# Normalised convolutional channel attention over 8x8 windows, gated, projected, with residual

A Trainium2 kernel in raw Bass, and a series of changes to it. Each change is traced through the code, then its result is given.

The kernel treats four images as two pairs of 128 partitions and walks 16 bands of 16 rows, with four steps of four window columns per band, 64 steps in all. The tensor engine builds the merged depthwise weights, then computes the channel mixing and depthwise products of later bands between the scores, gates, transposes and projections of the current step. The vector engine takes the statistics, normalises windows and does the softmax sums, gating and residual, while the scalar engine evacuates PSUM and applies Exp, Gelu and Sqrt; the sync queue issues most of the loads and every store. The last four steps use 32-wide head blocks in place of 64-wide ones. Every hand-over between engines is ordered by explicit counting semaphores such as `masked`, `gate_biased`, `mixed_ready` and `out_ready`.

## The inputs

The reference program's inputs, by name, type and shape:

~~~text
x: float32 [4, 64, 128, 128]
L0_conv_w_qkv: float32 [192, 64]
L0_conv_b_qkv: float32 [192]
L0_conv_w_dw: float32 [192, 1, 3, 3]
L0_conv_b_dw: float32 [192]
L0_conv_temperature: float32 [4, 1, 1]
L0_conv_w_mlp: float32 [64, 64]
L0_conv_b_mlp: float32 [64]
L0_conv_w_proj: float32 [64, 64]
L0_conv_b_proj: float32 [64]
~~~

## The kernel

This version passes the check below.

~~~python
from contextlib import ExitStack
import numpy as np
import concourse.bass as bass
from concourse import mybir
ALU = mybir.AluOpType
ACT = mybir.ActivationFunctionType
F32 = mybir.dt.float32
AX_X = mybir.AxisListType.X
B, C, H, W = 4, 64, 128, 128
HEADS, WS = 4, 8
HW = WS * WS
QKV = 3 * C
P = 2 * C
PAIRS = B // 2
TAPS = 9
EPS = 1e-5
BAND = 2 * WS
BANDS = H // BAND
CHUNKS = PAIRS * BANDS
COLS = W // WS
HALF = C // 2
NW = 4 * COLS
BATCH = 4
BATCHES = COLS // BATCH
STEPS = CHUNKS * BATCHES
TAIL = STEPS - BATCHES
PATCH = WS + 2
NPATCH = PATCH * PATCH
EDGES = 9
K = NPATCH + EDGES
FIXED = NPATCH + 3
TOP = FIXED + 3
PIECE = 12
PIECES = QKV // PIECE
WIDE = 2 * BATCH
STAT_ROWS = 512 // W
STATS = H // STAT_ROWS
SPLIT = 16
GATES = 3
LOOKS = (2, 2, 1, 1)
NEG = -3.0e38
TAP_ROWS = 32
PX = 2
TILES = P // TAP_ROWS
BUILDS = HW // (PX * TILES)
def band_of(n):
    return n if n < BANDS else CHUNKS - 1 - n
def rows_used(n):
    return TOP if band_of(n) == 0 else K if band_of(n) == BANDS - 1 else FIXED
def units():
    order = [("mean", 0), ("var", 0)]
    order += [("dw", 0, v) for v in range(3 * HALF // SPLIT)]
    for i in range(STEPS):
        order += fillers(i)
    return {name: at for at, name in enumerate(order)}
def fillers(i):
    n, a = i // BATCHES + 1, i % BATCHES
    if n == CHUNKS:
        return []
    if a < 2:
        fill = [("mix", n, g) for g in range(8 * a, 8 * a + 8)]
    else:
        fill = [("dw", n, v) for v in range(3 * (a - 2), 3 * (a - 2) + 3)]
    if (n, a) == (BANDS - 1, 0):
        fill += [("mean", 1)]
    if (n, a) == (BANDS - 1, 1):
        fill += [("var", 1)]
    return fill
def gates_in(i):
    return (0, 1) if i == 0 else (i + 1, i + 2) if i % 2 and i + 2 < STEPS else ()
def gelus_in(i):
    a = i % BATCHES
    return (0, 1) if i == 0 else (i, i + 1) if a == 2 else gates_in(i) if a == 3 else ()
def looks_until(i):
    return min(i // BATCHES * sum(LOOKS) + sum(LOOKS[:i % BATCHES]), STATS)
def build(nc, x, taps, hot, edges, weights, out):
    with ExitStack() as ctx:
        def sb(name, shape, dt=F32):
            return ctx.enter_context(nc.sbuf_tensor(name, shape, dt))
        def psum(name, shape):
            return ctx.enter_context(nc.psum_tensor(name, shape, F32))
        def sem(name):
            return ctx.enter_context(nc.semaphore(name))
        z = sb("z", [P, QKV, NW])
        dw = sb("dw", [P, QKV, HW])
        qkv = sb("qkv", [P, 2, 3, NW, HALF])
        staged = sb("staged", [P, 2, BAND, W])
        T = sb("T", [P, BAND + 2, W + 2])
        patches = sb("patches", [P, 2, COLS, NPATCH])
        seen = sb("seen", [P, 2, STAT_ROWS, W])
        scores = sb("scores", [P, WIDE, C])
        probs_t = sb("probs_t", [P, WIDE, C])
        v_t = sb("v_t", [P, BATCH * P])
        gate = sb("gate", [P, GATES, 2, BATCH, HW])
        neg_max = sb("neg_max", [P, WIDE])
        total = sb("total", [P, WIDE])
        inv_total = sb("inv_total", [P, WIDE])
        stats = sb("stats", [P, STATS, 6])
        mean_var = sb("mean_var", [P, 2])
        small = sb("small", [P, 8])
        head_mask = sb("head_mask", [P, HALF])
        zeros = sb("zeros", [P, 2 * (BAND + 2)])
        norm = sb("norm", [P, PAIRS, 2])
        sizes = (P, P, HW, 2 * P, QKV, C, HW, 1)
        consts = sb("consts", [P, sum(sizes)])
        at = [sum(sizes[:n]) for n in range(len(sizes) + 1)]
        ident, group_mean, mlp, proj, w1, other_head, b_mlp, b_proj = (
            consts[:, at[n]:at[n + 1]] for n in range(len(sizes)))
        tap_w = sb("tap_w", [P, 3, QKV])
        hot_b = patches[:].rearrange("p b w k -> p (b w k)")[:, 0:BUILDS * PX * K].rearrange("p (x k) -> p x k", k=K)
        loaded = qkv[:].rearrange("p a k w c -> p (a k w c)").rearrange("p (r w) -> p r w", w=W)
        first = [loaded[:, n * BAND:(n + 1) * BAND] for n in range(6)] + [staged[:, n] for n in range(2)]
        unit_ps = psum("unit_ps", [P, 4, 512])
        rest_ps = psum("rest_ps", [P, 4, 512])
        banks = [unit_ps, rest_ps]
        work = [unit_ps[:, 0:2], unit_ps[:, 2:4]]
        quarter = [half[:, 2 * m:2 * m + 2] for half in banks for m in range(2)]
        pair_ps = rest_ps[:, 0:2]
        turn_ps, proj_ps = pair_ps[:, 0], pair_ps[:, 1]
        score_ps = rest_ps[:, 2:4]
        gate_ps = score_ps[:, :, BATCH * C:]
        x_in = [sem(f"x_in{n}") for n in range(BANDS)]
        x_last = sem("x_last")
        consts_in = sem("consts_in")
        taps_in = sem("taps_in")
        hot_in = sem("hot_in")
        edges_in = sem("edges_in")
        t_in = sem("t_in")
        seen_in = [sem("seen_in0"), sem("seen_in1")]
        staged_in = [sem("staged_in0"), sem("staged_in1")]
        stored = [sem("stored0"), sem("stored1")]
        zeroed = sem("zeroed")
        taps_ready = sem("taps_ready")
        full = [sem("full0"), sem("full1")]
        free = [sem("free0"), sem("free1")]
        first_full = [sem(f"first_full{m}") for m in range(4)]
        first_free = [sem(f"first_free{m}") for m in range(4)]
        half_ready = sem("half_ready")
        chain = sem("chain")
        built = sem("built")
        dw_ready = sem("dw_ready")
        first_copied = sem("first_copied")
        aggregated = sem("aggregated")
        centred = sem("centred")
        deviated = sem("deviated")
        seen_done = sem("seen_done")
        patches_ready = sem("patches_ready")
        gate_done = sem("gate_done")
        scores_done = sem("scores_done")
        v_t_done = sem("v_t_done")
        mix_done = sem("mix_done")
        proj_done = sem("proj_done")
        masked = sem("masked")
        max_ready = sem("max_ready")
        shifted = sem("shifted")
        exp_ready = sem("exp_ready")
        total_ready = sem("total_ready")
        inv_ready = sem("inv_ready")
        probs_ready = sem("probs_ready")
        probs_t_ready = sem("probs_t_ready")
        v_t_ready = sem("v_t_ready")
        gate_biased = sem("gate_biased")
        gate_ready = sem("gate_ready")
        table_loaded = sem("table_loaded")
        mixed_ready = sem("mixed_ready")
        out_ready = sem("out_ready")
        narrow_scores = scores[:].rearrange("p w d -> p (w d)")[:, 0:WIDE * HALF].rearrange("p (w d) -> p w d", d=HALF)
        narrow_probs_t = probs_t[:].rearrange("p w d -> p (w d)")[:, 0:WIDE * HALF].rearrange("p (w d) -> p w d", d=HALF)
        def scores_of(i):
            return narrow_scores if i >= TAIL else scores[:]
        def probs_of(i):
            return narrow_probs_t if i >= TAIL else probs_t[:]
        number = units()
        halves = x.rearrange("(j b) c h w -> j (b c) h w", j=PAIRS)
        bands = out.rearrange("(j b) c h w -> j (b c) h w", j=PAIRS)
        def wait_full(engine, unit):
            engine.wait_ge(full[number[unit] % 2], number[unit] // 2 + 1)
        def wait_free(engine, unit):
            engine.wait_ge(free[number[unit] % 2], number[unit] // 2 + 1)
        def buffer(unit):
            return number[unit] % 2
        def band_rows(n):
            top = band_of(n) * BAND - 1
            return max(top, 0), min(top + BAND + 2, H), max(-top, 0)
        def evacuate_first(engine, copy, g):
            engine.wait_ge(first_full[g % 4], g // 4 + 1)
            copy(z[0:NPATCH, :, 4 * g:4 * g + 4].rearrange("p c (b t) -> p c b t", t=2),
                 quarter[g % 4][0:NPATCH, :, 0:2 * QKV].rearrange("p t (b c) -> p c b t", b=2)
                 ).then_inc(first_free[g % 4], 1)
        def evacuate_mix(engine, copy, n, g):
            unit = ("mix", n, g)
            wait_full(engine, unit)
            copy(z[0:NPATCH, :, 4 * g:4 * g + 4].rearrange("p c (b t) -> p c b t", t=2),
                 work[buffer(unit)][0:NPATCH, :, 0:2 * QKV].rearrange("p t (b c) -> p c b t", b=2)
                 ).then_inc(free[buffer(unit)], 1)
        def evacuate_dw(engine, copy, n, v):
            unit = ("dw", n, v)
            if n > 1:
                engine.wait_ge(v_t_done, (n - 1) * BATCHES)
            wait_full(engine, unit)
            kind, at = kind_of(v)
            copy(qkv[:, n % 2, kind, :, at:at + SPLIT],
                 work[buffer(unit)][:].rearrange("p a (c w) -> p w (a c)", w=NW)
                 ).then_inc(free[buffer(unit)], 1)
        def kind_of(v):
            return (2, 0, 1)[v // (HALF // SPLIT)], v % (HALF // SPLIT) * SPLIT
        block = ctx.enter_context(nc.Block())
        @block.sync
        def _(sp):
            def load_t(n):
                sp.wait_ge(patches_ready, n)
                lo, hi, to = band_rows(n)
                sp.dma_start(T[:, to:to + hi - lo, 1:1 + W], halves[n // BANDS, :, lo:hi, :]).then_inc(t_in, 16)
            def prefill(n):
                if n < 2:
                    sp.wait_ge(seen_done, 2 * BANDS)
                else:
                    sp.wait_ge(stored[n % 2], (n // 2) * 16)
                rows = slice(band_of(n) * BAND, (band_of(n) + 1) * BAND)
                sp.dma_start(staged[:, n % 2], halves[n // BANDS, :, rows, :]).then_inc(staged_in[n % 2], 16)
            def load_seen(i):
                for p in range(looks_until(i), looks_until(i + 1)):
                    if p >= 2:
                        sp.wait_ge(seen_done, 2 * BANDS + p - 1)
                    rows = slice(p * STAT_ROWS, (p + 1) * STAT_ROWS)
                    sp.dma_start(seen[:, p % 2], halves[1, :, rows, :]).then_inc(seen_in[p % 2], 16)
            def top_rows(which, p):
                wait_full(sp, ("dw", which * BANDS, 5))
                piece = slice(p * PIECE * NW, (p + 1) * PIECE * NW)
                sp.dma_start(z[FIXED:TOP].rearrange("p c w -> p (c w)")[:, piece],
                             edges[EDGES + 3 * which:EDGES + 3 * which + 3, piece]).then_inc(edges_in, 16)
            def store(n):
                sp.wait_ge(out_ready, (n + 1) * BATCHES)
                rows = slice(band_of(n) * BAND, (band_of(n) + 1) * BAND)
                sp.dma_start(bands[n // BANDS, :, rows, :], staged[:, n % 2]).then_inc(stored[n % 2], 16)
            for n in range(BANDS - 1):
                sp.dma_start(first[n], halves[0, :, n * BAND:(n + 1) * BAND, :]).then_inc(x_in[n], 16)
            sp.dma_start(first[-1][:, 0:BAND // 2], halves[0, :, H - BAND:H - BAND // 2, :]).then_inc(x_in[-1], 16)
            sp.dma_start(first[-1][:, BAND // 2:], halves[0, :, H - BAND // 2:, :]).then_inc(x_last, 16)
            sp.wait_ge(x_last, 16)
            sp.dma_start(z[NPATCH:K].rearrange("p c w -> p (c w)"), edges[0:EDGES]).then_inc(edges_in, 16)
            prefill(0)
            prefill(1)
            load_t(1)
            load_seen(0)
            for n in range(CHUNKS):
                if n + 2 < CHUNKS:
                    load_t(n + 2)
                if n:
                    store(n - 1)
                load_seen(BATCHES * n + 1)
                if n and n + 1 < CHUNKS:
                    prefill(n + 1)
                load_seen(BATCHES * n + 2)
                load_seen(BATCHES * n + 3)
                load_seen(BATCHES * n + 4)
                if 0 < n % BANDS < 5:
                    for p in range(4):
                        top_rows(n // BANDS, 4 * (n % BANDS - 1) + p)
            last = CHUNKS - 1
            for a in range(BATCHES):
                sp.wait_ge(out_ready, last * BATCHES + a + 1)
                columns = slice(a * BATCH * WS, (a + 1) * BATCH * WS)
                sp.dma_start(bands[PAIRS - 1, :, 0:BAND, columns],
                             staged[:, last % 2, :, columns]).then_inc(stored[last % 2], 16)
            sp.wait_ge(stored[0], 16 * (CHUNKS // 2))
            sp.wait_ge(stored[1], 16 * (CHUNKS // 2 - 1 + BATCHES))
        @block.gpsimd
        def _(pool):
            nc.gpsimd.memset(zeros[:], 0.0).then_inc(zeroed, 1)
        @block.scalar
        def _(act):
            act.dma_start(tap_w[:], taps).then_inc(taps_in, 16)
            act.dma_start(hot_b, hot).then_inc(hot_in, 16)
            act.dma_start(consts[:], weights).then_inc(consts_in, 16)
            def copy(to, of):
                return nc.scalar.activation(to, of, ACT.Copy)
            def evacuate_build(m):
                act.wait_ge(built, m + 1)
                px = PX * TILES
                copy(dw[0:K, :, m * px:(m + 1) * px].rearrange("p c (r x) -> p c r x", x=PX),
                     banks[m % 2][0:K, :, 0:PX * QKV].rearrange("p r (x c) -> p c r x", x=PX)).then_inc(dw_ready, 1)
            def deviation(pair):
                wait_free(act, ("var", pair))
                nc.scalar.activation(small[:, 3:4], small[:, 2:3], ACT.Sqrt).then_inc(deviated, 1)
            def exponent(i):
                act.wait_ge(shifted, i + 1)
                nc.scalar.activation(scores_of(i), scores_of(i), ACT.Exp).then_inc(exp_ready, 1)
            def v_up(i):
                act.wait_ge(v_t_done, i + 1)
                if i:
                    act.wait_ge(mix_done, i)
                nc.scalar.activation(v_t[:], turn_ps, ACT.Copy).then_inc(v_t_ready, 1)
            def gelu(j):
                act.wait_ge(gate_biased, j + 1)
                nc.scalar.activation(gate[:, j % GATES], gate[:, j % GATES], ACT.Gelu).then_inc(gate_ready, 1)
            def exp_table(k):
                if k:
                    act.wait_ge(table_loaded, k)
                nc.scalar.activation(small[:, 7:8], zeros[:, 0:1], ACT.Exp).then_inc(table_loaded, 1)
            for m in range(BUILDS):
                evacuate_build(m)
            act.wait_ge(zeroed, 1)
            nc.scalar.activation(small[:, 6:7], zeros[:, 0:1], ACT.Sqrt)
            act.wait_ge(x_in[0], 16)
            act.wait_ge(x_in[1], 16)
            copy(T[:, 1:, 1:1 + W], loaded[:, 0:BAND + 1]).then_inc(first_copied, 1)
            deviation(0)
            exp_table(0)
            for g in range(0, COLS, 2):
                evacuate_first(act, copy, g)
            for v in range(0, 6, 2):
                evacuate_dw(act, copy, 0, v)
            tables = 1
            for i in range(TAIL):
                n, a = i // BATCHES + 1, i % BATCHES
                more = n < CHUNKS
                if a < 2:
                    if more:
                        evacuate_mix(act, copy, n, 8 * a)
                        evacuate_mix(act, copy, n, 8 * a + 1)
                    exponent(i)
                    v_up(i)
                    if more:
                        for g in range(8 * a + 2, 8 * a + 6):
                            evacuate_mix(act, copy, n, g)
                if a == 2:
                    v_up(i)
                    exponent(i)
                    if more:
                        evacuate_dw(act, copy, n, 0)
                if a == 3:
                    exponent(i)
                    if more:
                        evacuate_dw(act, copy, n, 3)
                    v_up(i)
                if (n, a) == (BANDS - 1, 2):
                    deviation(1)
                now = gelus_in(i)
                for j in now:
                    gelu(j)
                    if more and a == 3 and j == now[0]:
                        evacuate_dw(act, copy, n, 4)
                if more and a == 3:
                    evacuate_dw(act, copy, n, 5)
                if now:
                    exp_table(tables)
                    tables += 1
                if more and a == 2:
                    evacuate_dw(act, copy, n, 2)
                if more and a < 2:
                    evacuate_mix(act, copy, n, 8 * a + 6)
                    evacuate_mix(act, copy, n, 8 * a + 7)
            for i in range(TAIL, STEPS):
                exponent(i)
                for j in gelus_in(i):
                    gelu(j)
                v_up(i)
                if gelus_in(i):
                    exp_table(tables)
        @block.vector
        def _(dve):
            links = [0]
            def copy(to, of):
                return nc.vector.tensor_copy(to, of)
            def link(ins):
                links[0] += 1
                ins.then_inc(chain, 1)
                dve.wait_ge(chain, links[0])
            def aggregate(pair):
                dve.wait_ge(seen_done, 2 * BANDS + pair * STATS)
                nc.vector.bn_aggr(mean_var[:], stats[:].rearrange("p n k -> p (n k)")).then_inc(aggregated, 1)
            def centre(pair):
                unit = ("mean", pair)
                wait_full(dve, unit)
                mean = norm[:, pair, 0:1]
                nc.vector.tensor_copy(mean, work[buffer(unit)][:, 0, 0:1]).then_inc(free[buffer(unit)], 1)
                wait_free(dve, unit)
                link(nc.vector.tensor_tensor(small[:, 0:1], mean_var[:, 0:1], mean, ALU.subtract))
                nc.vector.scalar_tensor_tensor(small[:, 1:2], small[:, 0:1], small[:, 0:1], mean_var[:, 1:2],
                                               op0=ALU.mult, op1=ALU.add).then_inc(centred, 1)
            def variance(pair):
                unit = ("var", pair)
                wait_full(dve, unit)
                nc.vector.tensor_scalar(small[:, 2:3], work[buffer(unit)][:, 0, 0:1], EPS, None,
                                        ALU.add).then_inc(free[buffer(unit)], 1)
            def normaliser(pair):
                dve.wait_ge(deviated, pair + 1)
                link(nc.vector.reciprocal(small[:, 4:5], small[:, 3:4]))
                link(nc.vector.scalar_tensor_tensor(small[:, 5:6], small[:, 4:5], small[:, 4:5], small[:, 2:3],
                                                    op0=ALU.mult, op1=ALU.mult))
                link(nc.vector.tensor_scalar(small[:, 5:6], small[:, 5:6], -0.5, 1.5, ALU.mult, ALU.add))
                link(nc.vector.tensor_tensor(norm[:, pair, 1:2], small[:, 4:5], small[:, 5:6], ALU.mult))
            def pad(edge, pair):
                size = edge.shape[1] * edge.shape[2]
                over = zeros[:, 0:size] if size <= 2 * (BAND + 2) else zeros[:, 0:1].to_broadcast([P, size])
                over = over.rearrange("p (r c) -> p r c", r=edge.shape[1])
                link(nc.vector.tensor_scalar(edge, over, norm[:, pair, 0:1], None, ALU.add))
            def pads(n):
                pair, band = n // BANDS, band_of(n)
                if n:
                    dve.wait_ge(t_in, n * 16)
                else:
                    dve.wait_ge(zeroed, 1)
                    dve.wait_ge(first_copied, 1)
                    dve.wait_ge(built, BUILDS)
                if n % BANDS == 0:
                    pad(T[:, :, 0:W + 2:W + 1], pair)
                if band == 0:
                    pad(T[:, 0:1, :], pair)
                if band == BANDS - 1:
                    pad(T[:, BAND + 1:, :], pair)
                if n == 1:
                    dve.wait_ge(first_full[3], COLS // 4)
                if n > 1:
                    wait_full(dve, ("mix", n - 1, COLS - 1))
            def normalise(n, b, at=0, size=COLS):
                pair = n // BANDS
                rows = T[:, b * WS:b * WS + PATCH, at * WS:]
                line = rows.ap[1][0]
                windows = bass.AP(rows.tensor, rows.offset, [rows.ap[0], [WS, size], [line, PATCH], [1, PATCH]])
                last = nc.vector.tensor_scalar(patches[:, b, at:at + size].rearrange("p w (r c) -> p w r c", r=PATCH),
                                               windows, norm[:, pair, 0:1], norm[:, pair, 1:2], ALU.subtract, ALU.mult)
                if b == 1:
                    last.then_inc(patches_ready if at + size == COLS else half_ready, 1)
            def look(p):
                dve.wait_ge(seen_in[p % 2], (p // 2 + 1) * 16)
                nc.vector.bn_stats(stats[:, p], seen[:, p % 2]).then_inc(seen_done, 1)
            def mix(i):
                dve.wait_ge(mix_done, i + 1)
                dve.wait_ge(gate_ready, i + 1)
                held = gate[:, i % GATES].rearrange("p b g y -> p b (g y)")
                nc.vector.tensor_tensor(held, pair_ps[:, :, 0:BATCH * HW], held, ALU.mult).then_inc(mixed_ready, 1)
            def scores_up(i):
                dve.wait_ge(scores_done, i + 1)
                if i:
                    dve.wait_ge(probs_t_ready, i)
                here = scores_of(i)
                size, mask = (HALF, head_mask[:]) if i >= TAIL else (C, other_head)
                over = [P, 2, BATCH, size]
                nc.vector.tensor_tensor(here.rearrange("p (h g) d -> p h g d", h=2),
                                        score_ps[:, :, 0:BATCH * size].rearrange("p h (g d) -> p h g d", d=size),
                                        mask.unsqueeze(1).unsqueeze(1).to_broadcast(over),
                                        ALU.add).then_inc(masked, 1)
                dve.wait_ge(masked, i + 1)
                nc.vector.tensor_reduce(neg_max[:], here, AX_X, ALU.max, negate=True).then_inc(max_ready, 1)
                dve.wait_ge(max_ready, i + 1)
                nc.vector.tensor_tensor(here, here, neg_max[:].unsqueeze(2).to_broadcast([P, WIDE, size]),
                                        ALU.add).then_inc(shifted, 1)
            def gate_up(j):
                dve.wait_ge(gate_done, j + 1)
                if j >= GATES:
                    dve.wait_ge(proj_done, j - GATES + 1)
                nc.vector.tensor_tensor(
                    gate[:, j % GATES], gate_ps.rearrange("p b (g y) -> p b g y", y=HW),
                    b_mlp.unsqueeze(1).unsqueeze(1).to_broadcast([P, 2, BATCH, HW]), ALU.add).then_inc(gate_biased, 1)
            def divide(i):
                dve.wait_ge(exp_ready, i + 1)
                here = scores_of(i)
                nc.vector.tensor_reduce(total[:], here, AX_X, ALU.add).then_inc(total_ready, 1)
                dve.wait_ge(total_ready, i + 1)
                nc.vector.reciprocal(inv_total[:], total[:]).then_inc(inv_ready, 1)
                dve.wait_ge(inv_ready, i + 1)
                nc.vector.tensor_tensor(here, here, inv_total[:].unsqueeze(2).to_broadcast([P, WIDE, here.shape[2]]),
                                        ALU.mult).then_inc(probs_ready, 1)
            def turn(i):
                dve.wait_ge(probs_ready, i + 1)
                if i:
                    dve.wait_ge(mix_done, i)
                nc.vector.transpose(probs_of(i).rearrange("p w d -> p (w d)"),
                                    scores_of(i).rearrange("p w d -> p (w d)")).then_inc(probs_t_ready, 1)
            def residual(i):
                n, a = i // BATCHES, i % BATCHES
                dve.wait_ge(proj_done, i + 1)
                dve.wait_ge(staged_in[n % 2], (n // 2 + 1) * 16)
                to = staged[:, n % 2, :, a * BATCH * WS:(a + 1) * BATCH * WS]
                nc.vector.scalar_tensor_tensor(to, proj_ps.rearrange("p (r c) -> p r c", r=BAND),
                                               b_proj, to, op0=ALU.add, op1=ALU.add).then_inc(out_ready, 1)
            dve.wait_ge(taps_in, 16)
            wide = tap_w
            nc.vector.tensor_tensor(wide[:, 0], wide[:, 0], wide[:, 1], ALU.mult).then_inc(taps_ready, 1)
            dve.wait_ge(taps_ready, 1)
            nc.vector.tensor_tensor(wide[:, 0], wide[:, 0], wide[:, 2], ALU.mult).then_inc(taps_ready, 1)
            for n in range(BANDS):
                dve.wait_ge(x_in[n], 16)
                for r in range(BAND // STAT_ROWS):
                    if n == BANDS - 1 and r == BAND // STAT_ROWS // 2:
                        dve.wait_ge(x_last, 16)
                    last = nc.vector.bn_stats(stats[:, n * (BAND // STAT_ROWS) + r],
                                              first[n][:, r * STAT_ROWS:(r + 1) * STAT_ROWS])
                last.then_inc(seen_done, 2)
            dve.wait_ge(consts_in, 16)
            link(nc.vector.tensor_tensor(head_mask[:], other_head[:, 0:HALF], other_head[:, HALF:], ALU.max))
            aggregate(0)
            centre(0)
            pads(0)
            variance(0)
            normaliser(0)
            for at in (0, COLS // 2):
                for b in range(2):
                    normalise(0, b, at, COLS // 2)
            for g in range(1, COLS, 2):
                evacuate_first(dve, copy, g)
            pads(1)
            normalise(1, 0)
            normalise(1, 1)
            for v in range(1, 6, 2):
                evacuate_dw(dve, copy, 0, v)
            for i in range(STEPS):
                n, a = i // BATCHES + 1, i % BATCHES
                if i:
                    mix(i - 1)
                if i == TAIL:
                    break
                if (n, a) == (BANDS - 1, 1):
                    centre(1)
                if (n, a) == (BANDS - 1, 2):
                    variance(1)
                scores_up(i)
                now = gates_in(i)
                if now:
                    gate_up(now[0])
                elif i:
                    residual(i - 1)
                divide(i)
                turn(i)
                if now:
                    if i:
                        residual(i - 1)
                    gate_up(now[1])
                if n < CHUNKS and a == 2:
                    evacuate_dw(dve, copy, n, 1)
                if (n, a) == (BANDS - 1, 2):
                    normaliser(1)
                if a == 2 and n + 1 < CHUNKS:
                    pads(n + 1)
                    normalise(n + 1, 0)
                if a == 3 and n + 1 < CHUNKS:
                    normalise(n + 1, 1)
                for p in range(looks_until(i), looks_until(i + 1)):
                    look(p)
                if looks_until(i) < STATS <= looks_until(i + 1):
                    aggregate(1)
            scores_up(TAIL)
            residual(TAIL - 1)
            divide(TAIL)
            turn(TAIL)
            scores_up(TAIL + 1)
            for i in range(TAIL + 1, STEPS):
                mix(i - 1)
                now = gates_in(i)
                if now:
                    gate_up(now[0])
                divide(i)
                residual(i - 1)
                turn(i)
                if now:
                    gate_up(now[1])
                if i + 1 < STEPS:
                    scores_up(i + 1)
            mix(STEPS - 1)
            residual(STEPS - 1)
        @block.tensor
        def _(pe):
            def take(unit):
                if number[unit] > 1:
                    pe.wait_ge(free[buffer(unit)], number[unit] // 2)
                return work[buffer(unit)]
            def build_dw(m):
                if m > 1:
                    pe.wait_ge(dw_ready, m - 1)
                for x in range(PX):
                    for r in range(TILES):
                        rows = slice(r * TAP_ROWS, (r + 1) * TAP_ROWS)
                        last = nc.tensor.matmul(banks[m % 2][0:K, r, x * QKV:(x + 1) * QKV],
                                                hot_b[rows, m * PX + x, :], tap_w[rows, 0], start=True, stop=True)
                last.then_inc(built, 1)
            def idle_products(count):
                for _ in range(count):
                    nc.tensor.matmul(rest_ps[:, 0, 0:QKV], group_mean, w1, start=True, stop=True)
            def group_mean_of(pair):
                unit = ("mean", pair)
                to = take(unit)
                pe.wait_ge(aggregated, pair + 1)
                nc.tensor.matmul(to[:, 0, 0:1], group_mean, mean_var[:, 0:1], start=True,
                                 stop=True).then_inc(full[buffer(unit)], 1)
            def group_var_of(pair):
                unit = ("var", pair)
                to = take(unit)
                pe.wait_ge(centred, pair + 1)
                nc.tensor.matmul(to[:, 0, 0:1], group_mean, small[:, 1:2], start=True,
                                 stop=True).then_inc(full[buffer(unit)], 1)
            def mix_channels(n, g):
                unit = ("mix", n, g)
                to = take(unit)
                if g == 0:
                    pe.wait_ge(patches_ready, n + 1)
                mix_group(to, g).then_inc(full[buffer(unit)], 1)
            def mix_group(to, g):
                for b in range(2):
                    for t in range(2):
                        image = slice(t * C, (t + 1) * C)
                        last = nc.tensor.matmul(
                            to[0:NPATCH, t, b * QKV:(b + 1) * QKV],
                            patches[image, b, g], w1[image],
                            start=True, stop=True)
                return last
            def mix_first(g):
                if g >= 4:
                    pe.wait_ge(first_free[g % 4], g // 4)
                if g == 0:
                    pe.wait_ge(half_ready, 1)
                    wait_free(pe, ("mean", 0))
                    wait_free(pe, ("var", 0))
                if g == COLS // 2:
                    pe.wait_ge(patches_ready, 1)
                mix_group(quarter[g % 4], g).then_inc(first_full[g % 4], 1)
            def depthwise(n, v):
                unit = ("dw", n, v)
                to = take(unit)
                if v == 0 and n == 0:
                    for m in range(4):
                        pe.wait_ge(first_free[m], COLS // 4)
                if v == 0 and n:
                    wait_free(pe, ("mix", n, COLS - 2))
                    wait_free(pe, ("mix", n, COLS - 1))
                if v == 0:
                    pe.wait_ge(edges_in, 16 * (1 + PIECES * sum(n >= m for m in (BANDS - 1, CHUNKS - 1))))
                used = rows_used(n)
                kind, at = kind_of(v)
                for m in range(SPLIT):
                    for h in range(2):
                        c = kind * C + h * HALF + at + m
                        last = nc.tensor.matmul(to[h * HW:(h + 1) * HW, m // 8, m % 8 * NW:(m % 8 + 1) * NW],
                                                dw[0:used, c, :], z[0:used, c, :], start=True, stop=True)
                last.then_inc(full[buffer(unit)], 1)
            def fill(units):
                for unit in units:
                    if unit[0] == "mix":
                        mix_channels(*unit[1:])
                    elif unit[0] == "dw":
                        depthwise(*unit[1:])
                    elif unit[0] == "mean":
                        group_mean_of(unit[1])
                    else:
                        group_var_of(unit[1])
            def qkv_of(n):
                wait_free(pe, ("dw", n, 4))
                wait_free(pe, ("dw", n, 5))
            def windows(i, g):
                at = 4 * (i % BATCHES * BATCH + g)
                return qkv[:, i // BATCHES % 2, :, at:at + 4].rearrange("p k w c -> p k (w c)")
            def side(b, h):
                return slice((h ^ b) * HW, (h ^ b) * HW + HW)
            def score(i):
                if i:
                    pe.wait_ge(masked, i)
                    pe.wait_ge(gate_biased, max(j for m in range(i) for j in gates_in(m)) + 1)
                if i >= TAIL:
                    return score_narrow(i)
                for g in range(BATCH):
                    q, k = windows(i, g)[:, 0], windows(i, g)[:, 1]
                    for b in range(2):
                        pair = slice(b * C, (b + 1) * C)
                        for h in range(2):
                            rows = slice(h * HW, (h + 1) * HW)
                            last = nc.tensor.matmul(score_ps[pair, h, g * C:(g + 1) * C], q[rows, pair], k[rows, pair],
                                                    start=True, stop=True)
                last.then_inc(scores_done, 1)
            def score_narrow(i):
                for g in range(BATCH):
                    q, k = windows(i, g)[:, 0], windows(i, g)[:, 1]
                    for w in range(4):
                        block = slice(w * HALF, (w + 1) * HALF)
                        for h in range(2):
                            rows = slice(h * HW, (h + 1) * HW)
                            last = nc.tensor.matmul(score_ps[block, h, g * HALF:(g + 1) * HALF], q[rows, block],
                                                    k[rows, block], start=True, stop=True, tile_position=(h * HW, w * HALF))
                last.then_inc(scores_done, 1)
            def gates(j, i):
                pe.wait_ge(masked, i + 1)
                if j:
                    pe.wait_ge(gate_biased, j)
                if j // BATCHES > i // BATCHES:
                    wait_free(pe, ("dw", j // BATCHES, 0))
                    wait_free(pe, ("dw", j // BATCHES, 1))
                for g in range(BATCH):
                    for b in range(2):
                        for h in range(2):
                            rows = slice(h * HW, (h + 1) * HW)
                            last = nc.tensor.matmul(gate_ps[side(b, h), b, g * HW:(g + 1) * HW],
                                                    windows(j, g)[rows, 2, b * C:(b + 1) * C], mlp[rows],
                                                    start=True, stop=True)
                last.then_inc(gate_done, 1)
            def turn_v(i):
                if i:
                    pe.wait_ge(mixed_ready, i)
                for g in range(BATCH):
                    last = nc.tensor.transpose(pair_ps[:, 0, g * P:(g + 1) * P], windows(i, g)[:, 2], ident)
                last.then_inc(v_t_done, 1)
            def apply_probs(i):
                pe.wait_ge(v_t_ready, i + 1)
                pe.wait_ge(probs_t_ready, i + 1)
                if i:
                    pe.wait_ge(out_ready, i)
                if i >= TAIL:
                    return apply_narrow(i)
                for g in range(BATCH):
                    for h in range(2):
                        at = slice((2 * g + h) * HW, (2 * g + h + 1) * HW)
                        for b in range(2):
                            rows = slice(b * C, (b + 1) * C)
                            last = nc.tensor.matmul(pair_ps[side(b, h), b, g * HW:(g + 1) * HW],
                                                    probs_t[rows, h * BATCH + g, :], v_t[rows, at],
                                                    start=True, stop=True)
                last.then_inc(mix_done, 1)
            def apply_narrow(i):
                for g in range(BATCH):
                    for h in range(2):
                        at = slice((2 * g + h) * HW, (2 * g + h + 1) * HW)
                        for w in range(4):
                            b, t = divmod(w, 2)
                            rows = slice(w * HALF, (w + 1) * HALF)
                            to = (h ^ b) * HW + t * HALF
                            last = nc.tensor.matmul(pair_ps[to:to + HALF, b, g * HW:(g + 1) * HW],
                                                    narrow_probs_t[rows, h * BATCH + g, :], v_t[rows, at],
                                                    start=True, stop=True, tile_position=(w * HALF, to))
                last.then_inc(mix_done, 1)
            def project(i):
                pe.wait_ge(mixed_ready, i + 1)
                for b in range(2):
                    last = nc.tensor.matmul(proj_ps[:, b * 4 * HW:(b + 1) * 4 * HW], proj[:, b * P:(b + 1) * P],
                                            gate[:, i % GATES, b].rearrange("p g (r c) -> p r g c", c=WS),
                                            start=True, stop=True)
                last.then_inc(proj_done, 1)
            pe.wait_ge(hot_in, 16)
            pe.wait_ge(taps_ready, 2)
            for m in range(BUILDS):
                build_dw(m)
            pe.wait_ge(dw_ready, BUILDS)
            pe.wait_ge(consts_in, 16)
            idle_products(18)
            group_mean_of(0)
            group_var_of(0)
            idle_products(6)
            for g in range(COLS):
                mix_first(g)
            for v in range(6):
                depthwise(0, v)
            for i in range(TAIL):
                units_now = fillers(i)
                now = gates_in(i)
                cut = (2, 4, 6) if i % BATCHES < 2 else (0, 1, 3) if i % BATCHES == 2 else (1, 2, 3)
                if i % BATCHES == 0:
                    qkv_of(i // BATCHES)
                if i == 0:
                    fill(units_now[:cut[0]])
                score(i)
                if i:
                    fill(units_now[:cut[0]])
                if now:
                    gates(now[0], i)
                if i:
                    project(i - 1)
                turn_v(i)
                fill(units_now[cut[0]:cut[1]])
                if now:
                    gates(now[1], i)
                fill(units_now[cut[1]:cut[2]])
                apply_probs(i)
                fill(units_now[cut[2]:])
            qkv_of(CHUNKS - 1)
            score(TAIL)
            for i in range(TAIL, STEPS):
                now = gates_in(i)
                if now:
                    gates(now[0], i)
                project(i - 1)
                turn_v(i)
                if now:
                    gates(now[1], i)
                if i + 1 < STEPS:
                    score(i + 1)
                apply_probs(i)
            project(STEPS - 1)
_ORDER = ("x", "taps", "hot", "edges", "weights")
def _hot():
    hot = np.zeros((TAP_ROWS, HW, K), np.float32)
    for y in range(WS):
        for x in range(WS):
            at = hot[:, y * WS + x]
            for tap in range(TAPS):
                dy, dx = divmod(tap, 3)
                at[tap, (y + dy) * PATCH + x + dx] = 1
                left, right = x == 0 and dx == 0, x == WS - 1 and dx == 2
                top, bottom = y == 0 and dy == 0, y == WS - 1 and dy == 2
                at[TAPS + tap, NPATCH:] = (1, -left, -right, -top, top and left, top and right,
                                           -bottom, bottom and left, bottom and right)
            at[2 * TAPS, NPATCH] = 1
    return hot.reshape(TAP_ROWS, BUILDS, TILES, PX, K).transpose(2, 0, 1, 3, 4).reshape(P, BUILDS * PX * K)
def _edges():
    w = np.arange(NW)
    g, b = w // 4, w // 2 % 2
    left, right, top, bottom = g == 0, g == COLS - 1, b == 0, b == 1
    top_rows = [top, top & left, top & right]
    rows = [w >= 0, left, right, *top_rows, bottom, bottom & left, bottom & right]
    rows += [w < 0] * 3 + top_rows
    return np.repeat(np.stack(rows)[:, None].astype(np.float32), QKV, 1).reshape(EDGES + 6, QKV * NW)
def _other_head():
    head = np.arange(P) % C // (C // HEADS)
    return np.where(head[:, None] == head[None, :C], 0.0, NEG).astype(np.float32)
def kernel(x, L0_conv_w_qkv, L0_conv_b_qkv, L0_conv_w_dw, L0_conv_b_dw, L0_conv_temperature, L0_conv_w_mlp,
           L0_conv_b_mlp, L0_conv_w_proj, L0_conv_b_proj):
    import concourse.bacc as _bacc
    from concourse.bass_utils import run_bass_kernel_spmd as _run
    def everywhere(row):
        return np.broadcast_to(row, (P, row.size))
    w_qkv, w_dw = np.asarray(L0_conv_w_qkv), np.asarray(L0_conv_w_dw).reshape(QKV, TAPS)
    b_qkv, b_dw = np.asarray(L0_conv_b_qkv), np.asarray(L0_conv_b_dw)
    f = w_qkv.dtype
    none = np.zeros((TAP_ROWS - 2 * TAPS - 1, QKV), f)
    ones = np.ones((TAPS, QKV), f)
    per_head = np.repeat(np.asarray(L0_conv_temperature).reshape(HEADS), C // HEADS)
    temper = np.concatenate([per_head, np.ones(2 * C, f)])
    chan = np.arange(P)
    group = (0.5 * (chan[:, None] // 2 == chan[None, :] // 2)).astype(f)
    w_proj = np.asarray(L0_conv_w_proj)
    proj = np.zeros((2, 2, HALF, 2, 2, C), f)
    for b in range(2):
        for h in range(2):
            for t in range(2):
                proj[h ^ b, t, :, b, t] = w_proj[:, h * HALF:(h + 1) * HALF].T
    arrays = {
        "x": np.asarray(x),
        "taps": np.concatenate([np.concatenate([
            np.concatenate([w_dw.T, w_dw.T, b_dw[None], none]),
            np.concatenate([ones, np.broadcast_to(b_qkv, (TAPS, QKV)), ones[:1], none]),
            np.broadcast_to(temper, (TAP_ROWS, QKV))], 1)] * TILES),
        "hot": _hot(),
        "edges": _edges(),
        "weights": np.concatenate([
            np.eye(P, dtype=f), group, np.concatenate([np.asarray(L0_conv_w_mlp).T] * 2),
            proj.reshape(P, 2 * P), np.concatenate([w_qkv.T] * 2), _other_head(),
            everywhere(np.asarray(L0_conv_b_mlp)), np.concatenate([np.asarray(L0_conv_b_proj)] * 2).reshape(P, 1)], 1),
    }
    nc = _bacc.Bacc("TRN2", target_bir_lowering=False, num_devices=1)
    given, args = {}, []
    for name in _ORDER:
        a = np.ascontiguousarray(arrays[name])
        given[f"in_{name}"] = a
        args.append(nc.dram_tensor(f"in_{name}", a.shape, mybir.dt.from_np(a.dtype), kind="ExternalInput").ap())
    args.append(nc.dram_tensor("out_y", (B, C, H, W), F32, kind="ExternalOutput").ap())
    build(nc, *args)
    return _run(nc, [given], core_ids=[0]).results[0]["out_y"]
~~~

## The check

Each version is built for the chip and then run in the instruction-level simulator with its race detector on. The run must end, and the outputs must be finite and agree with the reference within bounds. A version can fail by a data race (a PSUM bank conflict among them), a semaphore race, a deadlock, NaN or inf, wrong values, a read of memory that it has not written, or a refusal by the build. The simulator fills memory that was never written with NaN and refuses most reads of bytes that still belong to an earlier tile.

## Change 1, to the kernel above

~~~diff
--- before.py
+++ after.py
@@ -312,7 +312,7 @@
             for v in range(0, 6, 2):
                 evacuate_dw(act, copy, 0, v)
             tables = 1
-            for i in range(TAIL):
+            for i in range(STEPS):
                 n, a = i // BATCHES + 1, i % BATCHES
                 more = n < CHUNKS
                 if a < 2:
@@ -351,13 +351,6 @@
                 if more and a < 2:
                     evacuate_mix(act, copy, n, 8 * a + 6)
                     evacuate_mix(act, copy, n, 8 * a + 7)
-            for i in range(TAIL, STEPS):
-                exponent(i)
-                for j in gelus_in(i):
-                    gelu(j)
-                v_up(i)
-                if gelus_in(i):
-                    exp_table(tables)
         @block.vector
         def _(dve):
             links = [0]
~~~

The scalar engine's main loop now runs over all `STEPS`, and its separate loop for the last four steps, which ordered `exponent`, `gelu` and `v_up` differently, is removed. Two things are to be checked: whether `v_up` ahead of `exponent` at `TAIL + 2` closes no cycle of waits with the vector and tensor engines, and whether both last `gelu` calls still meet `gate_biased` and `gate_ready` in order.

`TAIL` is 60 and `STEPS` is 64, so at steps 60 to 63 `n` is 16, `more` is False and every `evacuate_mix` and `evacuate_dw` call is skipped. `v_up(62)` waits for `v_t_done` 63 and `mix_done` 62. `turn_v(62)` needs `mixed_ready` 62 from `mix(61)`, which needs `apply_probs(61)`, fed by `v_up(61)`, `turn(61)` and `residual(60)`. `turn(61)` rests on `exponent(61)`, issued earlier on the scalar engine. On the vector engine `scores_up(62)` stands before `mix(61)` and `divide(62)` after it, and `divide(62)` is the first wait for `exp_ready` 63. So `v_up(62)` never depends on `exponent(62)`, which then finds `shifted` 63. No circle closes.

`gelus_in(62)` is `(62, 63)`, and it is empty at 60, 61 and 63. `gate_up(62)` and `gate_up(63)` stand in the vector engine's step 61 and raise `gate_biased` to 63 and 64, the counts the two `gelu` calls wait for. They raise `gate_ready` to 63 and 64, awaited by `mix(62)` and `mix(63)`. `exp_table(tables)` still waits for the number of earlier table loads. Both places hold.

Verdict: it passes the check.

Result: the version passed the check.

## Change 2, to the kernel above

~~~diff
--- before.py
+++ after.py
@@ -739,7 +739,7 @@
                 build_dw(m)
             pe.wait_ge(dw_ready, BUILDS)
             pe.wait_ge(consts_in, 16)
-            idle_products(18)
+            idle_products(24)
             group_mean_of(0)
             group_var_of(0)
             idle_products(6)
@@ -747,7 +747,7 @@
                 mix_first(g)
             for v in range(6):
                 depthwise(0, v)
-            for i in range(TAIL):
+            for i in range(STEPS):
                 units_now = fillers(i)
                 now = gates_in(i)
                 cut = (2, 4, 6) if i % BATCHES < 2 else (0, 1, 3) if i % BATCHES == 2 else (1, 2, 3)
@@ -769,19 +769,6 @@
                 fill(units_now[cut[1]:cut[2]])
                 apply_probs(i)
                 fill(units_now[cut[2]:])
-            qkv_of(CHUNKS - 1)
-            score(TAIL)
-            for i in range(TAIL, STEPS):
-                now = gates_in(i)
-                if now:
-                    gates(now[0], i)
-                project(i - 1)
-                turn_v(i)
-                if now:
-                    gates(now[1], i)
-                if i + 1 < STEPS:
-                    score(i + 1)
-                apply_probs(i)
             project(STEPS - 1)
 _ORDER = ("x", "taps", "hot", "edges", "weights")
 def _hot():
~~~

The tensor engine's main loop now covers all `STEPS`, replacing a tail that issued `score(i + 1)` before `apply_probs(i)`, and `idle_products(18)` becomes `idle_products(24)`. Two things are to be checked: whether the vector engine's early `scores_up(i + 1)` waits on nothing that itself waits for that engine's later work, and whether `score` and `gates` reuse `score_ps` and `gate_ps` only after `masked` and `gate_biased`.

`fillers(i)` is empty for steps 60 to 63, so there the loop issues `score(i)`, any gates, `project(i - 1)`, `turn_v(i)` and `apply_probs(i)`; `score(61)` now follows `apply_probs(60)`. The vector engine calls `scores_up(61)` before `mix(60)`. `apply_probs(60)` waits for `v_t_ready` 61, `probs_t_ready` 61 and `out_ready` 60; `turn(60)` and `residual(59)` precede `scores_up(61)`, and `v_up(60)` waits for `turn_v(60)` and `mix_done` 60, behind `exponent(60)`, which needs `scores_up(60)`. Before `scores_up(62)` stand `scores_up(61)`, `mix(60)`, `residual(60)`, `turn(61)` and both `gate_up` calls, all that `apply_probs(61)` and `score(62)` need from the vector engine. Before `scores_up(63)` stand `mix(61)`, `residual(61)` and `turn(62)`. No wait points forward.

`score(61)` waits for `masked` 61 and `gate_biased` 62. `gates(62, 61)` waits for `masked` 62 and `gates(63, 61)` also for `gate_biased` 63. `score(62)` and `score(63)` wait for `gate_biased` 64, with `masked` 62 and 63. Every earlier read of those two banks is thereby finished. The six added `idle_products` follow `dw_ready` and raise no semaphore.

Verdict: it passes the check.

Result: the version passed the check.

## Change 3, to the kernel above

~~~diff
--- before.py
+++ after.py
@@ -67,7 +67,9 @@
         fill += [("var", 1)]
     return fill
 def gates_in(i):
-    return (0, 1) if i == 0 else (i + 1, i + 2) if i % 2 and i + 2 < STEPS else ()
+    if i >= TAIL:
+        return (i + 2,) if i < TAIL + 2 else ()
+    return (0, 1) if i == 0 else (i + 1, i + 2) if i % 2 else ()
 def gelus_in(i):
     a = i % BATCHES
     return (0, 1) if i == 0 else (i, i + 1) if a == 2 else gates_in(i) if a == 3 else ()
@@ -164,6 +166,9 @@
         table_loaded = sem("table_loaded")
         mixed_ready = sem("mixed_ready")
         out_ready = sem("out_ready")
+        last_mixed = sem("last_mixed")
+        last_projected = sem("last_projected")
+        last_out = sem("last_out")
         narrow_scores = scores[:].rearrange("p w d -> p (w d)")[:, 0:WIDE * HALF].rearrange("p (w d) -> p w d", d=HALF)
         narrow_probs_t = probs_t[:].rearrange("p w d -> p (w d)")[:, 0:WIDE * HALF].rearrange("p (w d) -> p w d", d=HALF)
         def scores_of(i):
@@ -258,13 +263,19 @@
                     for p in range(4):
                         top_rows(n // BANDS, 4 * (n % BANDS - 1) + p)
             last = CHUNKS - 1
-            for a in range(BATCHES):
+            for a in range(BATCHES - 1):
                 sp.wait_ge(out_ready, last * BATCHES + a + 1)
                 columns = slice(a * BATCH * WS, (a + 1) * BATCH * WS)
                 sp.dma_start(bands[PAIRS - 1, :, 0:BAND, columns],
                              staged[:, last % 2, :, columns]).then_inc(stored[last % 2], 16)
+            columns = slice((BATCHES - 1) * BATCH * WS, W)
+            for b in range(2):
+                sp.wait_ge(last_out, b + 1)
+                rows = slice(b * WS, (b + 1) * WS)
+                sp.dma_start(bands[PAIRS - 1, :, rows, columns],
+                             staged[:, last % 2, rows, columns]).then_inc(stored[last % 2], 16)
             sp.wait_ge(stored[0], 16 * (CHUNKS // 2))
-            sp.wait_ge(stored[1], 16 * (CHUNKS // 2 - 1 + BATCHES))
+            sp.wait_ge(stored[1], 16 * (CHUNKS // 2 - 1 + BATCHES + 1))
         @block.gpsimd
         def _(pool):
             nc.gpsimd.memset(zeros[:], 0.0).then_inc(zeroed, 1)
@@ -431,6 +442,21 @@
                 dve.wait_ge(gate_ready, i + 1)
                 held = gate[:, i % GATES].rearrange("p b g y -> p b (g y)")
                 nc.vector.tensor_tensor(held, pair_ps[:, :, 0:BATCH * HW], held, ALU.mult).then_inc(mixed_ready, 1)
+            def finish():
+                i = STEPS - 1
+                n = CHUNKS - 1
+                columns = slice((BATCHES - 1) * BATCH * WS, W)
+                dve.wait_ge(mix_done, i + 1)
+                dve.wait_ge(gate_ready, i + 1)
+                for b in range(2):
+                    held = gate[:, i % GATES, b].rearrange("p g y -> p (g y)")
+                    nc.vector.tensor_tensor(held, pair_ps[:, b, 0:BATCH * HW], held, ALU.mult).then_inc(last_mixed, 1)
+                for b in range(2):
+                    dve.wait_ge(last_projected, b + 1)
+                    to = staged[:, n % 2, b * WS:(b + 1) * WS, columns]
+                    of = proj_ps[:, b * BATCH * HW:(b + 1) * BATCH * HW]
+                    nc.vector.scalar_tensor_tensor(to, of.rearrange("p (r c) -> p r c", r=WS), b_proj, to,
+                                                   op0=ALU.add, op1=ALU.add).then_inc(last_out, 1)
             def scores_up(i):
                 dve.wait_ge(scores_done, i + 1)
                 if i:
@@ -543,23 +569,20 @@
                     aggregate(1)
             scores_up(TAIL)
             residual(TAIL - 1)
+            gate_up(TAIL + 2)
             divide(TAIL)
             turn(TAIL)
             scores_up(TAIL + 1)
             for i in range(TAIL + 1, STEPS):
                 mix(i - 1)
-                now = gates_in(i)
-                if now:
-                    gate_up(now[0])
                 divide(i)
                 residual(i - 1)
+                if i == TAIL + 1:
+                    gate_up(TAIL + 3)
                 turn(i)
-                if now:
-                    gate_up(now[1])
                 if i + 1 < STEPS:
                     scores_up(i + 1)
-            mix(STEPS - 1)
-            residual(STEPS - 1)
+            finish()
         @block.tensor
         def _(pe):
             def take(unit):
@@ -733,6 +756,13 @@
                                             gate[:, i % GATES, b].rearrange("p g (r c) -> p r g c", c=WS),
                                             start=True, stop=True)
                 last.then_inc(proj_done, 1)
+            def project_last():
+                i = STEPS - 1
+                for b in range(2):
+                    pe.wait_ge(last_mixed, b + 1)
+                    nc.tensor.matmul(proj_ps[:, b * 4 * HW:(b + 1) * 4 * HW], proj[:, b * P:(b + 1) * P],
+                                     gate[:, i % GATES, b].rearrange("p g (r c) -> p r g c", c=WS),
+                                     start=True, stop=True).then_inc(last_projected, 1)
             pe.wait_ge(hot_in, 16)
             pe.wait_ge(taps_ready, 2)
             for m in range(BUILDS):
@@ -772,17 +802,16 @@
             qkv_of(CHUNKS - 1)
             score(TAIL)
             for i in range(TAIL, STEPS):
-                now = gates_in(i)
-                if now:
-                    gates(now[0], i)
+                if i == TAIL + 1:
+                    gates(TAIL + 3, i)
                 project(i - 1)
                 turn_v(i)
-                if now:
-                    gates(now[1], i)
+                if i == TAIL:
+                    gates(TAIL + 2, i)
                 if i + 1 < STEPS:
                     score(i + 1)
                 apply_probs(i)
-            project(STEPS - 1)
+            project_last()
 _ORDER = ("x", "taps", "hot", "edges", "weights")
 def _hot():
     hot = np.zeros((TAP_ROWS, HW, K), np.float32)
~~~

The last two gate products move to separate steps, and the final step's mixing, projection, residual and store are each split in two. Two things are to be checked: whether `project_last` writes no part of `proj_ps` that `finish` has still to read as mixing input through `pair_ps`, and whether `gates(TAIL + 2, TAIL)` and `gate_up(TAIL + 2)` respect `masked`, `gate_biased` and `proj_done` without a deadlock.

`proj_ps` is `pair_ps[:, 1]`, a single 2 KiB bank. `finish` mixes in two instructions: the first reads `pair_ps[:, 0, 0:256]` and raises `last_mixed` to 1, the second reads `pair_ps[:, 1, 0:256]` and raises it to 2. `project_last` releases its first matmul at `last_mixed` 1, and that matmul writes `proj_ps[:, 0:256]`, the very columns the second mixing instruction reads. Nothing orders that write after that read. The tensor engine can destroy the lower window row's attention output, and two engines use one bank at once, which the Trainium skill ("PSUM — Partial Sum Buffer") calls a collision the hardware does not arbitrate.

`gates(62, 60)` waits for `masked` 61 and `gate_biased` 62, both given before it by `scores_up(60)` and `gate_up(61)`. `gate_up(62)` waits for `gate_done` 63 and `proj_done` 60, and `project(59)` precedes that gate product. This place holds.

A second fault follows: the residual released at `last_projected` 1 reads this bank while the second matmul writes columns 256 to 511. The first matmul meets the unfinished mixing read earlier. The change has a data race.

Verdict: it fails with a data race.

Result: the version failed with a data race.

~~~text
PsumBankConflict: PSUM bank conflict (core 0): PE WRITE(rest_ps) and the earlier DVE READ(rest_ps) both use PSUM bank 5, partitions 0-31, and nothing orders them: the earlier instruction is DVE instruction #791 and engine PE is only synchronized with DVE instructions through #790. Two engines may not access one 2048-byte PSUM bank within the same 32-partition quadrant at the same time, reads included and whether or not their bytes overlap (here partitions 0-127 on DVE and 0-127 on PE): the bank is one single-ported RAM per partition and the hardware does not arbitrate. On trn2 the NEFF runs to completion and NRT reports TRAINIUM_NC_ERROR_TYPE_PSUM_COLLISION (NRT_EXEC_COMPLETED_WITH_ERR, code 1004), a colliding read can return corrupted data and a colliding Activation or DVE write is mostly dropped; measured for every pairing of a PE write, an Activation read or write and a DVE read or write in one block, clean across quadrants and across banks. Order the two with a semaphore wait, or put them on different banks. (neuron-cc's scheduler fences such pairs, in a pass concourse does not run; Tile serializes the accesses to each PSUM bank.)
[cut]
~~~

## Change 4, to the kernel above

~~~diff
--- before.py
+++ after.py
@@ -67,7 +67,9 @@
         fill += [("var", 1)]
     return fill
 def gates_in(i):
-    return (0, 1) if i == 0 else (i + 1, i + 2) if i % 2 and i + 2 < STEPS else ()
+    if i >= TAIL:
+        return (i + 2,) if i < TAIL + 2 else ()
+    return (0, 1) if i == 0 else (i + 1, i + 2) if i % 2 else ()
 def gelus_in(i):
     a = i % BATCHES
     return (0, 1) if i == 0 else (i, i + 1) if a == 2 else gates_in(i) if a == 3 else ()
@@ -164,6 +166,9 @@
         table_loaded = sem("table_loaded")
         mixed_ready = sem("mixed_ready")
         out_ready = sem("out_ready")
+        last_mixed = sem("last_mixed")
+        last_projected = sem("last_projected")
+        last_out = sem("last_out")
         narrow_scores = scores[:].rearrange("p w d -> p (w d)")[:, 0:WIDE * HALF].rearrange("p (w d) -> p w d", d=HALF)
         narrow_probs_t = probs_t[:].rearrange("p w d -> p (w d)")[:, 0:WIDE * HALF].rearrange("p (w d) -> p w d", d=HALF)
         def scores_of(i):
@@ -258,13 +263,19 @@
                     for p in range(4):
                         top_rows(n // BANDS, 4 * (n % BANDS - 1) + p)
             last = CHUNKS - 1
-            for a in range(BATCHES):
+            for a in range(BATCHES - 1):
                 sp.wait_ge(out_ready, last * BATCHES + a + 1)
                 columns = slice(a * BATCH * WS, (a + 1) * BATCH * WS)
                 sp.dma_start(bands[PAIRS - 1, :, 0:BAND, columns],
                              staged[:, last % 2, :, columns]).then_inc(stored[last % 2], 16)
+            columns = slice((BATCHES - 1) * BATCH * WS, W)
+            for b in range(2):
+                sp.wait_ge(last_out, b + 1)
+                rows = slice(b * WS, (b + 1) * WS)
+                sp.dma_start(bands[PAIRS - 1, :, rows, columns],
+                             staged[:, last % 2, rows, columns]).then_inc(stored[last % 2], 16)
             sp.wait_ge(stored[0], 16 * (CHUNKS // 2))
-            sp.wait_ge(stored[1], 16 * (CHUNKS // 2 - 1 + BATCHES))
+            sp.wait_ge(stored[1], 16 * (CHUNKS // 2 - 1 + BATCHES + 1))
         @block.gpsimd
         def _(pool):
             nc.gpsimd.memset(zeros[:], 0.0).then_inc(zeroed, 1)
@@ -431,6 +442,21 @@
                 dve.wait_ge(gate_ready, i + 1)
                 held = gate[:, i % GATES].rearrange("p b g y -> p b (g y)")
                 nc.vector.tensor_tensor(held, pair_ps[:, :, 0:BATCH * HW], held, ALU.mult).then_inc(mixed_ready, 1)
+            def finish():
+                i = STEPS - 1
+                n = CHUNKS - 1
+                columns = slice((BATCHES - 1) * BATCH * WS, W)
+                dve.wait_ge(mix_done, i + 1)
+                dve.wait_ge(gate_ready, i + 1)
+                for b in range(2):
+                    held = gate[:, i % GATES, b].rearrange("p g y -> p (g y)")
+                    nc.vector.tensor_tensor(held, pair_ps[:, b, 0:BATCH * HW], held, ALU.mult).then_inc(last_mixed, 1)
+                for b in range(2):
+                    dve.wait_ge(last_projected, b + 1)
+                    to = staged[:, n % 2, b * WS:(b + 1) * WS, columns]
+                    of = proj_ps[:, b * BATCH * HW:(b + 1) * BATCH * HW]
+                    nc.vector.scalar_tensor_tensor(to, of.rearrange("p (r c) -> p r c", r=WS), b_proj, to,
+                                                   op0=ALU.add, op1=ALU.add).then_inc(last_out, 1)
             def scores_up(i):
                 dve.wait_ge(scores_done, i + 1)
                 if i:
@@ -543,23 +569,20 @@
                     aggregate(1)
             scores_up(TAIL)
             residual(TAIL - 1)
+            gate_up(TAIL + 2)
             divide(TAIL)
             turn(TAIL)
             scores_up(TAIL + 1)
             for i in range(TAIL + 1, STEPS):
                 mix(i - 1)
-                now = gates_in(i)
-                if now:
-                    gate_up(now[0])
                 divide(i)
                 residual(i - 1)
+                if i == TAIL + 1:
+                    gate_up(TAIL + 3)
                 turn(i)
-                if now:
-                    gate_up(now[1])
                 if i + 1 < STEPS:
                     scores_up(i + 1)
-            mix(STEPS - 1)
-            residual(STEPS - 1)
+            finish()
         @block.tensor
         def _(pe):
             def take(unit):
@@ -733,6 +756,13 @@
                                             gate[:, i % GATES, b].rearrange("p g (r c) -> p r g c", c=WS),
                                             start=True, stop=True)
                 last.then_inc(proj_done, 1)
+            def project_last():
+                i = STEPS - 1
+                for b in range(2):
+                    pe.wait_ge(last_mixed, b + 1)
+                    nc.tensor.matmul(pair_ps[:, b, BATCH * HW:], proj[:, b * P:(b + 1) * P],
+                                     gate[:, i % GATES, b].rearrange("p g (r c) -> p r g c", c=WS),
+                                     start=True, stop=True).then_inc(last_projected, 1)
             pe.wait_ge(hot_in, 16)
             pe.wait_ge(taps_ready, 2)
             for m in range(BUILDS):
@@ -772,17 +802,16 @@
             qkv_of(CHUNKS - 1)
             score(TAIL)
             for i in range(TAIL, STEPS):
-                now = gates_in(i)
-                if now:
-                    gates(now[0], i)
+                if i == TAIL + 1:
+                    gates(TAIL + 3, i)
                 project(i - 1)
                 turn_v(i)
-                if now:
-                    gates(now[1], i)
+                if i == TAIL:
+                    gates(TAIL + 2, i)
                 if i + 1 < STEPS:
                     score(i + 1)
                 apply_probs(i)
-            project(STEPS - 1)
+            project_last()
 _ORDER = ("x", "taps", "hot", "edges", "weights")
 def _hot():
     hot = np.zeros((TAP_ROWS, HW, K), np.float32)
~~~

The last two gate products move to separate steps, and the final step is handled in two halves, with `project_last` writing the upper columns of `pair_ps`. Two things are to be checked: whether the gate slots and `gate_ps` are free when `gates` and `gate_up` reach them at `TAIL` and `TAIL + 1`, and whether `finish` reads each projected half where `project_last` put it, ordered by `last_projected`.

Slot 62 % 3 = 2 held step 59 and slot 63 % 3 = 0 held step 60. `gate_up(62)` waits for `proj_done` 60 and `gate_up(63)` for 61, raised by `project(59)` and `project(60)`. `gates(62, 60)` waits for `masked` 61 and `gate_biased` 62, and `gates(63, 61)` for 62 and 63. `gate_up(62)` precedes `scores_up(61)`, so each count arrives without a circle. Slots and `gate_ps` are free.

`project_last` writes `pair_ps[:, b, 256:512]`: half 0 goes to the first bank of `pair_ps`, half 1 to the second. `finish` reads `proj_ps`, which is `pair_ps[:, 1]`, at columns 0 to 255 for half 0. That read is released by `last_projected` 1, raised by the first matmul. The second matmul, released at `last_mixed` 2, writes columns 256 to 511 of that same bank, and only `last_projected` 2 marks its end. Read and write are unordered on one bank, across all quadrants.

Half 0 is also the wrong data: those columns hold the lower window row's attention output. That would show only in the finished values; the bank race comes at the read itself.

Verdict: it fails with a data race.

Result: the version failed with a data race.

~~~text
PsumBankConflict: PSUM bank conflict (core 0): DVE READ(rest_ps) and the earlier PE WRITE(rest_ps) both use PSUM bank 5, partitions 0-31, and nothing orders them: the earlier instruction is PE instruction #7772 and engine DVE is only synchronized with PE instructions through #7771. Two engines may not access one 2048-byte PSUM bank within the same 32-partition quadrant at the same time, reads included and whether or not their bytes overlap (here partitions 0-127 on PE and 0-127 on DVE): the bank is one single-ported RAM per partition and the hardware does not arbitrate. On trn2 the NEFF runs to completion and NRT reports TRAINIUM_NC_ERROR_TYPE_PSUM_COLLISION (NRT_EXEC_COMPLETED_WITH_ERR, code 1004), a colliding read can return corrupted data and a colliding Activation or DVE write is mostly dropped; measured for every pairing of a PE write, an Activation read or write and a DVE read or write in one block, clean across quadrants and across banks. Order the two with a semaphore wait, or put them on different banks. (neuron-cc's scheduler fences such pairs, in a pass concourse does not run; Tile serializes the accesses to each PSUM bank.)
[cut]
~~~
